# A change to a kernel

A Trainium2 kernel in raw Bass. Each change is traced through the code before it is run; then its result is given, and at the end why.

## The inputs

From the reference program:

~~~python
kernel_name = 'mk_seq_postln_d2_jaxref_r8_812db2'
~~~

The reference program's inputs, by name, type and shape:

~~~text
L0_attn_x: float32 [4, 512, 512]
L0_attn_wq: float32 [512, 4096]
L0_attn_wk: float32 [512, 1024]
L0_attn_wv: float32 [512, 1024]
L0_attn_wo: float32 [4096, 512]
L0_ffn_w12: float32 [1024, 512]
L0_ffn_b12: float32 [1024]
L0_ffn_w3: float32 [512, 512]
L0_ffn_b3: float32 [512]
L1_attn_w_attn: float32 [512, 1536]
L1_attn_b_attn: float32 [1536]
L1_attn_w_proj: float32 [512, 512]
L1_attn_b_proj: float32 [512]
L1_ffn_w12: float32 [1024, 512]
L1_ffn_b12: float32 [1024]
L1_ffn_w3: float32 [512, 512]
L1_ffn_b3: float32 [512]
~~~

## The kernel

This version passes the check below. Parts that the changes do not touch are left out, as marked.

~~~python
import numpy as np
import concourse.bass as bass
from concourse import mybir
from contextlib import ExitStack
P = 128
BATCH, SEQ, HID = 4, 512, 512
U = 2
HALVES = BATCH // U
TT = SEQ // P
HC = HID // P
GROUPS, QH, HD = 8, 4, 128
L0_SCALE = float(HD) ** -0.5
STEPS = GROUPS * U
H1, D1 = 32, 16
CH = HID // P
HPC = P // D1
TRI = TT * (TT + 1) // 2
# ... lines 18 to 21 left out
def build(nc, x, wq, wkv, wo, w12, b12, w3, wc, battn, wproj, bias_rows, rope, mask0, rel, slopes, ident, headmask, out):
# ... lines 23 to 25 left out
    with ctx:
        def sb(name, shape, dt=f32):
            return ctx.enter_context(nc.sbuf_tensor(name, shape, dt))
        def sem(name):
            return ctx.enter_context(nc.semaphore(name))
        stage = sb("stage", [P, 2, 1024])
        w_h = {s: sb(f"w{s}_h", [P, HC * 512], f32r) for s in ("q0", "q1", "o", "kv")}
        w_l = {s: sb(f"w{s}_l", [P, HC * 512], f32r) for s in ("q0", "q1", "o", "kv")}
        xn = sb("xn", [P, U, TT, HID])
        xT_h = sb("xT_h", [P, U, HC, SEQ], f32r)
        xT_l = sb("xT_l", [P, U, HC, SEQ], f32r)
# ... lines 37 to 40 left out
        v_hl = sb("v_hl", [P, 2, 2, TT, P], f32r)
# ... lines 42 to 53 left out
        work = sb("work", [P, 5, 512])
# ... lines 55 to 58 left out
        ident_t = sb("ident_t", [P, P])
# ... lines 60 to 68 left out
        stats = sb("stats", [P, TT, 6])
        meanvar = sb("meanvar", [P, TT, 2])
        newton = sb("newton", [P, 4, TT])
        bank = [ctx.enter_context(nc.psum_tensor(f"bank{i}", [P, 512], f32)) for i in range(8)]
        A, S, T, O = bank[0:2], bank[2:4], bank[4:6], bank[6:8]
# ... lines 74 to 83 left out
        s_x = [sem(f"x_loaded{u}") for u in range(U)]
        s_store = [sem(f"out_stored{u}") for u in range(U)]
        s_bias = sem("bias_row_loaded")
        s_bias_used = sem("bias_row_used")
        s_biased = sem("residual_biased")
        s_ln = sem("layernorm_done")
        s_tr_done = sem("transposed_x")
        s_tr = [sem(f"xT_bank_full{i}") for i in range(2)]
        s_tr_h = sem("xT_high_done")
        s_xT = sem("xT_ready")
        s_tr_free = [sem(f"xT_bank_free{i}") for i in range(2)]
# ... lines 95 to 101 left out
        s_o_free = [sem(f"out_bank_free{i}") for i in range(2)]
# ... lines 103 to 125 left out
        s_d_free = [sem(f"ffn_down_bank_free{i}") for i in range(2)]
# ... lines 127 to 138 left out
        s1_exp = sem("l1_exp_done")
        s1_t = [sem(f"l1_transpose_bank_full{i}") for i in range(2)]
        s1_pT_h = sem("l1_pT_high_done")
        s1_pT = sem("l1_pT_ready")
# ... lines 143 to 148 stand in the diff
        s1_pr = sem("l1_proj_full")
        s1_pr_free = sem("l1_proj_used")
        c_dve = sem("vector_chain")
        N_CONST = 9
        s_seen = {e: sem(f"wait_passed_{e}") for e in ("dve", "pool", "pe")}
        def free(eng, s, uses):
            eng.wait_ge(s, uses + 1)
# ... lines 156 to 160 left out
        def _(sp):
            def load_x(hf, u):
                if hf > 0:
                    sp.wait_ge(s_store[u], 16 * hf)
                sp.dma_start(xn[:, u, :, :], x[hf * U + u]).then_inc(s_x[u], 16)
            def store(hf, u):
                sp.wait_ge(s_ln, hf * 8 + 7 + u)
                sp.dma_start(out[hf * U + u], xn[:, u, :, :]).then_inc(s_store[u], 16)
            def load(m, src, cols):
                for i in range(2):
                    free(sp, s_stage_free[i], m)
                    sp.dma_start(stage[:, i, 0:cols // 2], src[:, i * (cols // 2):(i + 1) * (cols // 2)]) \
                        .then_inc(s_stage[i], 16)
            def load_bias(k, row):
                free(sp, s_bias_used, k)
                sp.dma_start(bias_t[:, :], bias_rows[row]).then_inc(s_bias, 16)
            for s in (*s_stage_free, s_bias_used):
                sp.sem_inc(s, 1)
            sp.dma_start(ident_t[:, :], ident).then_inc(s_ident, 16)
# ... lines 180 to 186 left out
            for hf in range(HALVES):
# ... lines 188 to 217 left out
                for k in range(6):
                    load(m + 7 + k, wc[(2 + k) % CH], 1536)
# ... lines 220 to 222 left out
            for u in range(U):
                store(HALVES - 1, u)
            for u in range(U):
                sp.wait_ge(s_store[u], 16 * HALVES)
        @block.gpsimd
        def _(pool):
            def split(m, slot, fill, cols, also=()):
                free(pool, s_w_free[slot], fill)
                for name, val in also:
                    free(pool, s_w_free[name], val)
                key = {"kv0": "kv", "kv1": "kv", "m": "kv"}.get(slot, slot)
                off = 1024 if slot == "kv1" else 0
                for i in range(2):
# ... lines 236 to 238 left out
                    pool.sem_inc(s_seen["pool"], 1)
                    nc.gpsimd.tensor_copy(w_h[key][:, part], src).then_inc(s_split, 1)
                    pool.wait_ge(s_split, 2 * m + i + 1)
                    low = nc.gpsimd.tensor_tensor(w_l[key][:, part], src, word(w_h[key][:, part]), ALU.subtract)
                    low.then_inc(s_stage_free[i], 1)
# ... lines 244 to 259 stand in the diff
                f = {s: hf * FILLS[s] for s in FILLS}
                with pool.Fori(0, GROUPS // 2) as g2:
                    m = hf * SLABS + g2 * 6
                    for p in range(2):
# ... lines 264 to 269 left out
                split(m + 2, "o", f["o"] + 8, 2048)
                split(m + 3, "m", f["m"], 1536, also=[("kv0", f["kv0"] + 4), ("kv1", f["kv1"] + 4)])
                add_bias(hf, 0, 1)
# ... lines 273 to 280 stand in the diff
                add_bias(hf, 2, 3)
        def three(out_ap, ah, al, bh, bl, first=True, last=True, skip=False):
            nc.tensor.matmul(out_ap, ah, bh, start=first, stop=False, skip_group_check=skip)
            nc.tensor.matmul(out_ap, ah, bl, start=False, stop=False, skip_group_check=skip)
            return nc.tensor.matmul(out_ap, al, bh, start=False, stop=last, skip_group_check=skip)
        def project(out_ap, key, width, col, u, off=0):
            for c in range(HC):
                a = off + c * width + col
                last = three(out_ap, w_h[key][:, a:a + P], w_l[key][:, a:a + P],
                             xT_h[:, u, c, :], xT_l[:, u, c, :], c == 0, c == HC - 1)
            return last
        def down(out_ap, key, t):
            for c in range(4):
                last = three(out_ap, aT_h[:, c, t * P:(t + 1) * P], aT_l[:, c, t * P:(t + 1) * P],
                             w_h[key][:, c * 512:(c + 1) * 512], w_l[key][:, c * 512:(c + 1) * 512],
                             c == 0, c == 3)
            return last
        Q_BANK = ((1, 0), (1, 1), (0, 2), (1, 2))
# ... lines 299 to 303 left out
        def rows_use(c):
            return 5 * c + 8 if c + 1 < CH else 5 * CH - 1
        @block.tensor
        def _(pe):
            pe.wait_ge(s_ident, 16)
            def transpose_x(hf, st, u):
                if st == 0:
                    pe.wait_ge(s_x[u], hf * 16 + 16)
                else:
                    pe.wait_ge(s_ln, hf * 8 + (st - 1) * 2 + u + 1)
                for c in range(HC):
                    free(pe, s_tr_free[c % 2], (hf * 8 + st * 2 + u) * 2 + c // 2)
                    for t in range(TT):
                        last = nc.tensor.transpose(T[c % 2][:, t * P:(t + 1) * P], xn[:, u, t, c * P:(c + 1) * P],
                                                   ident_t[:, :])
# ... lines 319 to 324 stand in the diff
                def k():
                    pe.wait_ge(s_w[f"kv{p}"], hf * FILLS["kv0"] + g + 1)
                    free(pe, s_a_free[0], 3 * n)
                    project(A[0][:, :], "kv", 256, 0, u, off=1024 * p).then_inc(s_a[0], 1)
                def v():
                    free(pe, s_a_free[0], 3 * n + 1)
                    project(A[0][:, :], "kv", 256, P, u, off=1024 * p).then_inc(s_a[0], 1)
                def kv_used():
                    if u == 1:
                        pe.wait_ge(s_a[0], 3 * n + 2)
                        pe.sem_inc(s_w_free[f"kv{p}"], 1)
                def q(h):
                    if h == 0:
                        pe.wait_ge(s_w[f"q{p}"], hf * FILLS[f"q{p}"] + g + 1)
                    b, use = Q_BANK[h]
                    free(pe, s_a_free[b], 3 * n + use)
                    project(A[b][:, :], f"q{p}", 512, h * P, u).then_inc(s_a[b], 1)
                def q_used():
                    if u == 1:
                        pe.wait_ge(s_a[1], 3 * n + 3)
                        pe.sem_inc(s_w_free[f"q{p}"], 1)
                def scores(n, h, u):
# ... lines 347 to 349 left out
                    for i in range(TT):
                        if i % 2 == 0:
                            free(pe, s_s_free[i // 2], 4 * n + h)
                        lo = P if i == 0 else 0
                        k0 = (i - 1) * P + lo
                        last = three(S[i // 2][:, (i % 2) * 256 + lo:(i % 2) * 256 + 256],
                                     q_h[:, h % 2, i * P:(i + 1) * P], q_l[:, h % 2, i * P:(i + 1) * P],
                                     k_h[:, u, k0:(i + 1) * P], k_l[:, u, k0:(i + 1) * P])
                        if i % 2 == 1:
                            last.then_inc(s_s[i // 2], 1)
                def transposes(n, h):
                    pe.wait_ge(s_p, 4 * n + h + 1)
                    for b in range(2):
                        free(pe, s_t_free[b], (5 * n + h + (h > 0)) if b == 0 else (4 * n + h))
                        for k, (i, j) in enumerate(T_BLOCKS[b]):
                            c0 = (j - i + 1) * P
                            last = nc.tensor.transpose(T[b][:, k * P:(k + 1) * P],
                                                       probs[:, h % 2, i, c0:c0 + P], ident_t[:, :])
                        last.then_inc(s_t[b], 1)
                def v_transposes():
                    pe.wait_ge(s_vT, n + 1)
                    free(pe, s_t_free[0], 5 * n + 1)
                    for t in range(TT):
                        last = nc.tensor.transpose(T[0][:, t * P:(t + 1) * P], work[:, 4, t * P:(t + 1) * P],
                                                   ident_t[:, :])
                    last.then_inc(s_t[0], 1)
                def pv(n, h, u):
# ... lines 377 to 380 left out
                    free(pe, s_o_free[b], 4 * n + h // 2)
                    for j in range(TT):
                        w = 2 * P if j < 3 else P
                        seg = slice(j * 2 * P, j * 2 * P + w)
                        last = three(O[b][:, j * P:j * P + w], v_hl[:, u, 0, j, :], v_hl[:, u, 1, j, :],
                                     pT_h[:, h % 2, seg], pT_l[:, h % 2, seg], j == 0, j == 3, skip=True)
                    last.then_inc(s_o[b], 1)
                def wo_tile(n, t):
# ... lines 389 to 392 left out
                    free(pe, s_o_free[b], 4 * n + 2 + t // 2)
                    down(O[b][:, :], "o", t).then_inc(s_o[b], 1)
                def wo_used(n):
                    if ub == 1:
                        pe.wait_ge(s_o[1], 4 * n + 4)
                        pe.sem_inc(s_w_free["o"], 1)
                if front:
                    k()
                if back:
                    pv(n1, 1, ub)
                if front:
                    q(0)
                if back:
                    transposes(n1, 3)
                    pv(n1, 2, ub)
                if front:
                    v()
                    q(1)
                if back:
                    pv(n1, 3, ub)
                if front:
# ... lines 414 to 416 left out
                if back:
                    wo_tile(n1, 0)
                if front:
# ... lines 420 to 423 left out
                if back:
                    wo_tile(n1, 1)
                if front:
                    scores(n, 2, u)
                    v_transposes()
                    q(3)
                    transposes(n, 1)
                if back:
                    wo_tile(n1, 2)
                if front:
                    q_used()
                if back:
                    wo_tile(n1, 3)
                if front:
# ... lines 438 to 440 left out
                if back:
                    wo_used(n1)
            def ffn_up(hf, layer, u, ms):
                f = hf * 4 + layer * 2 + u
                pe.wait_ge(s_xT, (hf * 8 + (2 * layer + 1) * 2 + u) * 4 + 4)
                if layer == 1:
                    free(pe, s1_pr_free, hf * 8 + 8)
                for m in ms:
# ... lines 449 to 452 left out
                    free(pe, s_h_free[m % 2], 2 * f + m // 2)
# ... lines 454 to 456 left out
                    if m % 2 == 1 and u == 1:
                        pe.wait_ge(s_h[1], 2 * f + m // 2 + 1)
                        pe.sem_inc(s_w_free[key], 1)
            def ffn_down(hf, layer, u):
# ... lines 461 to 463 left out
                for t in range(TT):
                    free(pe, s_d_free[t % 2], 2 * f + t // 2)
                    down(O[t % 2][:, :], "o", t).then_inc(s_d[t % 2], 1)
                if u == 1:
                    pe.wait_ge(s_d[1], 2 * f + 2)
                    pe.sem_inc(s_w_free["o"], 1)
            def l1_batch(a0, hf, u):
                def project_chunk(c, col, width=384):
                    return project(O[c % 2][:, :], "q0" if c % 2 else "kv", width, col * P, u)
                def k(c):
                    slot = ("m", "q0")[c % 2]
                    pe.wait_ge(s_w[slot], hf * FILLS[slot] + u * 2 + (1, 6)[c % 2] + c // 2)
                    free(pe, s1_nat, a0 + max(c - 1, 0))
                    project_chunk(c, 1).then_inc(s1_prep, 1)
                def q(c):
                    pe.wait_ge(s1_raw, 3 * (a0 + c) + 1)
                    project_chunk(c, 0).then_inc(s1_prep, 1)
                def v(c):
                    pe.wait_ge(s1_raw, 3 * (a0 + c) + 2)
                    project_chunk(c, 2).then_inc(s1_prep, 1)
                def v_transposes(c):
                    pe.wait_ge(s1_raw, 3 * (a0 + c) + 3)
                    pe.sem_inc(s_w_free[("m", "q0")[c % 2]], 1)
                    for t in range(TT):
                        last = nc.tensor.transpose(O[c % 2][:, t * P:(t + 1) * P], work[:, 4, t * P:(t + 1) * P],
                                                   ident_t[:, :])
                    last.then_inc(s1_prep, 1)
                def reciprocal_rows(c):
                    b = O[(c + 1) % 2]
                    pe.wait_ge(s1_recip, a0 + c + 1)
# ... lines 494 to 500 stand in the diff
                def scores(H, i):
                    c, k = divmod(H, HPC)
                    par, r = divmod(k, 4)
                    if i == Q_ORDER[0] and k == 0:
                        pe.wait_ge(s1_k, a0 + c + 1)
                    if i == Q_ORDER[0] and r == 0:
                        pe.wait_ge(s1_q, 2 * (a0 + c) + par + 1)
                    if i == Q_ORDER[0] and H > 0:
                        pe.wait_ge(s1_exp, 4 * (a0 * HPC + H - 1) + 1)
# ... lines 510 to 514 left out
                def transposes(H, j):
                    Hg = a0 * HPC + H
# ... lines 517 to 520 left out
                    for i in range(j, TT):
                        p0 = (i * (i + 1) // 2 + j) * P
                        last = nc.tensor.transpose(T[j % 2][:, (i - j) * P:(i - j + 1) * P],
                                                   probs1[:, H % 2, p0:p0 + P], ident_t[:, :])
                    last.then_inc(s1_t[j % 2], 1)
                def pv(H, j):
                    c, k = divmod(H, HPC)
                    Hg = a0 * HPC + H
                    if j == 0:
                        pe.wait_ge(s1_vone, Hg + 2)
                        if k == 0:
                            free(pe, s1_rows, a0 + c)
# ... lines 533 to 535 left out
                    last = three(O[c % 2][:, j * P:512], vo[0][:, j, :], vo[1][:, j, :],
                                 pT1_h[:, off:off + w], pT1_l[:, off:off + w], k == 0 and j == 0,
                                 k == HPC - 1 and j == TT - 1, skip=True)
                    if j == TT - 1:
                        last.then_inc(s1_pv, 1)
# ... lines 541 to 543 left out
                v_transposes(0)
                free(pe, s1_pr_free, a0)
                for i in Q_ORDER:
                    scores(0, i)
                for H in range(H1):
                    c, k8 = divmod(H, HPC)
# ... lines 550 to 553 left out
                    if k8 == 0 and c:
# ... lines 555 to 557 left out
                    if H > 0:
                        pv(H - 1, 3)
                    transposes(H, 1)
                    if ahead:
# ... lines 562 to 569 stand in the diff
                            transposes(H, 3)
                        if H == H1 - 1 and j == 1:
                            reciprocal_rows(c)
                pv(H1 - 1, 3)
            for s in (*s_tr_free, *s_a_free, *s_s_free, *s_t_free, *s_o_free, *s_h_free, *s_d_free, s1_nat, s1_rows,
                      s1_pr_free, s1_pv, s1_pv):
                pe.sem_inc(s, 1)
            with pe.Fori(0, HALVES) as hf:
                n0 = hf * STEPS
                transpose_x(hf, 0, 0)
                pe.wait_ge(s_xT, hf * 32 + 4)
                def other_batch():
                    transpose_x(hf, 0, 1)
                    pe.wait_ge(s_xT, hf * 32 + 8)
# ... lines 584 to 586 left out
                l0_step(n0 + 3, hf, 0, 1, 1, True, True)
                with pe.Fori(1, GROUPS // 2) as g2:
                    for s in range(4):
                        l0_step(n0 + g2 * 4 + s, hf, g2, s // 2, s % 2, True, True)
# ... lines 591 to 597 stand in the diff
                    ffn_up(hf, layer, 1, (0, 1))
                    ffn_down(hf, layer, 0)
                    ffn_up(hf, layer, 1, (2, 3))
                    if layer == 0:
# ... lines 602 to 611 stand in the diff
                    for t in range(TT):
                        down(bank[t][:, :], "o", t).then_inc(s1_pr, 1)
                pe.wait_ge(s1_pr, hf * 8 + 8)
                pe.sem_inc(s_w_free["o"], 1)
                ffn(1)
        @block.scalar
        def _(act):
            def copy(dst, src):
                return nc.scalar.activation(dst, src, ACT.Copy)
            def transpose_x(hf, st, u):
                for c in range(HC):
                    act.wait_ge(s_tr[c % 2], (hf * 8 + st * 2 + u) * 2 + c // 2 + 1)
                    copy(xT_h[:, u, c, :], T[c % 2][:, :]).then_inc(s_tr_h, 1)
            def l0_step(n, u, front, back, between=None):
                n1 = n - 1 if back else None
                ub = 1 - u
                def swap(item):
                    b, use = (0, 0) if item == 0 else Q_BANK[item - 1]
                    sbuf = item % 2
                    sidx = (3 * n + item // 2) if sbuf == 0 else (2 * n + item // 2)
                    act.wait_ge(s_a[b], 3 * n + use + 1)
                    free(act, s_swap_free[sbuf], sidx)
                    copy(work[0:64, sbuf, :], A[b][64:128, :])
                    copy(work[64:128, sbuf, :], A[b][0:64, :]).then_inc(s_swap[sbuf], 1)
                def high(item):
                    dst = k_h[:, u, :] if item == 0 else q_h[:, (item - 1) % 2, :]
                    act.wait_ge(s_rot, 5 * n + item + 1)
                    copy(dst, work[:, 2 + item % 2, :]).then_inc(s_rot_h, 1)
                def v_copy():
                    act.wait_ge(s_a[0], 3 * n + 2)
                    copy(work[:, 4, :], A[0][:, :]).then_inc(s_vT, 1)
                    act.wait_ge(s_vT, n + 1)
                    act.sem_inc(s_a_free[0], 1)
                def exps(n, h):
                    for i in range(TT):
# ... lines 647 to 652 left out
                def pT_high(n, h):
                    for b in range(2):
                        act.wait_ge(s_t[b], (5 * n + 1 + h + (h > 0)) if b == 0 else (4 * n + h + 1))
                        w = len(T_BLOCKS[b]) * P
                        copy(pT_h[:, h % 2, b * 512:b * 512 + w], T[b][:, 0:w]).then_inc(s_pT_h, 1)
                def v_high():
                    act.wait_ge(s_t[0], 5 * n + 2)
                    copy(v_hl[:, u, 0, :, :], T[0][:, :].rearrange("p (t d) -> p t d", d=P)).then_inc(s_v_h, 1)
                def aT_high(n, h):
                    act.wait_ge(s_o[h % 2], 4 * n + h // 2 + 1)
                    copy(aT_h[:, h, :], O[h % 2][:, :]).then_inc(s_aT_h, 1)
                if front:
                    swap(0)
                    high(0)
                if back:
                    aT_high(n1, 1)
                if front:
                    swap(1)
                    high(1)
                if back:
                    pT_high(n1, 3)
                    aT_high(n1, 2)
                if front:
                    v_copy()
                    swap(2)
                if back:
                    aT_high(n1, 3)
                if front:
# ... lines 681 to 696 left out
            def ffn_tanh(hf, layer, u, m):
                f = hf * 4 + layer * 2 + u
                act.wait_ge(s_h[m % 2], 2 * f + m // 2 + 1)
                if m >= 2:
                    act.wait_ge(s_g, 4 * f + m - 1)
                nc.scalar.activation(work[:, m % 2, :], (A, S)[m % 2][0][:, :], ACT.Tanh, scale=0.5,
                                     bias=hb12_t[:, layer, m:m + 1]).then_inc(s_tanh, 1)
# ... lines 704 to 710 stand in the diff
                        act.wait_ge(s1_aT, a0 + max(c - 1, 0) + 1)
                    nc.scalar.activation(work[:, buf, :], O[c % 2][:, :], ACT.Identity,
                                         bias=battn_t[:, col * CH + c:col * CH + c + 1]).then_inc(s1_raw, 1)
                    act.wait_ge(s1_raw, 3 * (a0 + c) + k + 1)
                def k_prep(c):
                    raw(c, 0, 1, 3)
                    copy(k_h[:, c % 2, :], work[:, 3, :]).then_inc(s1_kh, 1)
                def q_prep(c):
                    raw(c, 1, 0, 2)
                def q_high(c, e):
                    nc.scalar.activation(q_h[:, e, :], work[:, 2, :], ACT.Copy,
# ... lines 722 to 724 left out
                def v_high(c):
                    act.wait_ge(s1_prep, 5 * a0 + prep_use(c) + 4)
                    act.wait_ge(s1_vone, HPC * (a0 + c) + 1)
                    copy(v_hl[:, 0, 0, :, :], O[c % 2][:, :].rearrange("p (t d) -> p t d", d=P)).then_inc(s1_vh, 1)
                def rows_copy(c):
                    act.wait_ge(s1_prep, 5 * a0 + rows_use(c) + 1)
                    if c == CH - 1:
                        act.wait_ge(s1_aT, a0 + c + 1)
                    copy(work[:, 4, :], O[(c + 1) % 2][:, :]).then_inc(s1_rows, 1)
                def aT_high(c):
                    act.wait_ge(s1_nat, a0 + c + 2)
                    copy(aT_h[:, c, :], work[:, 4, :]).then_inc(s1_aT_h, 1)
                def table(H):
# ... lines 738 to 740 left out
                    nc.scalar.activation(work[:, H % 2, :], rel_t[:, :], ACT.Copy,
                                         scale=slopes_t[:, h:h + 1]).then_inc(s1_tab, 1)
                def exp(H, i):
# ... lines 744 to 747 left out
                    act.wait_ge(s1_masked, 4 * (a0 * HPC + H) + Q_ORDER.index(i) + 1)
# ... lines 749 to 752 left out
                def pT_high(H, j):
                    off, w = PT_UNIT[j]
                    act.wait_ge(s1_t[j % 2], 2 * (a0 * HPC + H) + j // 2 + 1)
                    copy(pT1_h[:, off:off + w], T[j % 2][:, 0:w]).then_inc(s1_pT_h, 1)
# ... lines 757 to 766 left out
                for H in range(H1):
                    c, k8 = divmod(H, HPC)
                    ahead = H + 1 < H1
                    pT_high(H, 0)
                    if k8 == 0 and c:
# ... lines 772 to 776 left out
                        exp(H + 1, Q_ORDER[1])
                    pT_high(H, 2)
                    if ahead:
                        exp(H + 1, Q_ORDER[2])
# ... lines 781 to 786 stand in the diff
                        if k8 == 3:
                            q_prep(c + 1)
                            q_high(c + 1, 0)
                        if k8 == 4:
                            v_prep(c + 1)
                        if k8 == 6:
# ... lines 793 to 796 left out
                    if c + 1 < CH and k8 == 6:
# ... lines 798 to 800 left out
                aT_high(CH - 1)
            for s in s_swap_free:
                act.sem_inc(s, 1)
            with act.Fori(0, HALVES) as hf:
# ... lines 805 to 812 left out
                    for s in range(4):
                        l0_step(n0 + g2 * 4 + s, s % 2, True, True)
                l0_step(n0 + STEPS, 0, False, True)
# ... lines 816 to 822 stand in the diff
                    gated_high(f0, 0)
                    ffn_tanh(hf, layer, 0, 2)
                    gated_high(f0, 1)
# ... lines 826 to 833 left out
                    ffn_tanh(hf, layer, 1, 2)
                    ffn_tanh(hf, layer, 1, 3)
                    gated_high(f1, 2)
# ... lines 837 to 845 stand in the diff
            count = [0]
            def link(ins):
                count[0] += 1
# ... lines 849 to 854 left out
            def low(dst, src, high):
                return nc.vector.tensor_tensor(dst, src, word(high), ALU.subtract)
            def transpose_x(hf, st, u):
                for c in range(HC):
                    dve.wait_ge(s_tr_h, (hf * 8 + st * 2 + u) * 4 + c + 1)
                    low(xT_l[:, u, c, :], T[c % 2][:, :], xT_h[:, u, c, :]).then_inc(s_xT, 1)
                    dve.wait_ge(s_xT, (hf * 8 + st * 2 + u) * 4 + c + 1)
                    dve.sem_inc(s_tr_free[c % 2], 1)
            def l0_step(n, u, front, back, between=None):
                n1 = n - 1 if back else None
                ub = 1 - u
                def rotate(item):
# ... lines 867 to 869 left out
                    rot = work[:, 2 + item % 2, :]
                    dve.wait_ge(s_swap[sbuf], sidx + 1)
                    nc.vector.tensor_tensor(rot, A[b][:, :], cos_t[:, :], ALU.mult).then_inc(s_a_free[b], 1)
                    link(nc.vector.tensor_tensor(work[:, sbuf, :], work[:, sbuf, :], sin_t[:, :], ALU.mult))
                    nc.vector.tensor_tensor(rot, rot, work[:, sbuf, :], ALU.add).then_inc(s_rot, 1)
                    dve.wait_ge(s_rot, 5 * n + item + 1)
                    dve.sem_inc(s_swap_free[sbuf], 1)
                def rot_low(item):
                    dve.wait_ge(s_rot_h, 5 * n + item + 1)
                    rot = work[:, 2 + item % 2, :]
                    if item == 0:
                        low(k_l[:, u, :], rot, k_h[:, u, :]).then_inc(s_k, 1)
                    else:
                        q = (item - 1) % 2
                        low(q_l[:, q, :], rot, q_h[:, q, :]).then_inc(s_q, 1)
                def mask(n, h):
                    for i in range(TT):
                        lo = P if i == 0 else 0
                        col = (h % 2) * 4 + i
                        if i % 2 == 0:
                            dve.wait_ge(s_s[i // 2], 4 * n + h + 1)
                            dve.sem_inc(s_seen["dve"], 1)
# ... lines 892 to 895 left out
                        if i % 2 == 1:
                            dve.wait_ge(s_masked, 16 * n + 4 * h + i + 1)
                            dve.sem_inc(s_s_free[i // 2], 1)
                def normalise(n, h):
                    c0 = (h % 2) * 4
                    dve.wait_ge(s_exp, 16 * n + 4 * h + 4)
                    link(nc.vector.reciprocal(recips[:, c0:c0 + 4], sums[:, 0, c0:c0 + 4]))
                    for i in range(TT):
                        lo = P if i == 0 else 0
                        p = probs[:, h % 2, i, lo:256]
                        last = nc.vector.tensor_scalar(p, p, recips[:, c0 + i:c0 + i + 1], None, ALU.mult)
                    last.then_inc(s_p, 1)
                def pT_low(n, h):
                    for b in range(2):
# ... lines 910 to 912 left out
                        last = low(pT_l[:, h % 2, seg], T[b][:, 0:w], pT_h[:, h % 2, seg])
                        last.then_inc(s_t_free[b], 1)
                    free(dve, s_t_free[1], 4 * n + h + 1)
                    dve.sem_inc(s_pT, 1)
                def v_low():
                    dve.wait_ge(s_v_h, n + 1)
                    low(v_hl[:, u, 1, :, :], T[0][:, :].rearrange("p (t d) -> p t d", d=P),
                        v_hl[:, u, 0, :, :]).then_inc(s_v, 1)
                    dve.wait_ge(s_v, n + 1)
                    dve.sem_inc(s_t_free[0], 1)
                def aT_low(n, h):
                    dve.wait_ge(s_aT_h, 4 * n + h + 1)
                    low(aT_l[:, h, :], O[h % 2][:, :], aT_h[:, h, :]).then_inc(s_aT, 1)
                    dve.wait_ge(s_aT, 4 * n + h + 1)
                    dve.sem_inc(s_o_free[h % 2], 1)
                def accumulate(n, u, t):
                    dve.wait_ge(s_o[t % 2], 4 * n + 3 + t // 2)
                    nc.vector.tensor_tensor(xn[:, u, t, :], O[t % 2][:, :], xn[:, u, t, :], ALU.add)\
                        .then_inc(s_o_free[t % 2], 1)
                restart()
                if front:
                    rotate(0)
# ... lines 935 to 953 stand in the diff
                    normalise(n, 0)
                    rotate(3)
                    mask(n, 1)
# ... lines 957 to 960 left out
                if back:
                    accumulate(n1, ub, 0)
                if front:
                    normalise(n, 1)
                    v_low()
                if back:
                    accumulate(n1, ub, 1)
                if front:
                    mask(n, 2)
                    rotate(4)
                if back:
                    accumulate(n1, ub, 2)
                if front:
                    rot_low(4)
                    normalise(n, 2)
                    pT_low(n, 1)
                if back:
# ... lines 978 to 990 stand in the diff
                var, y, y2, z = (newton[:, k, :] for k in range(4))
                link(nc.vector.tensor_scalar(var, meanvar[:, :, 1], EPS, None, ALU.add))
                link(nc.vector.tensor_scalar(y.bitcast(i32), var.bitcast(i32), 1, None, ALU.logical_shift_right))
                link(nc.vector.tensor_scalar(y.bitcast(i32), y.bitcast(i32), -1.0, RSQRT_MAGIC, ALU.mult, ALU.add))
                for _ in range(3):
# ... lines 996 to 1005 stand in the diff
                e = work[:, m % 2, :]
                g = work[:, 2 + m % 2, :]
                dve.wait_ge(s_tanh, 4 * f + m + 1)
# ... lines 1009 to 1011 left out
                                               ALU.add, ALU.mult).then_inc(s_g, 1)
                dve.wait_ge(s_g, 4 * f + m + 1)
                dve.sem_inc(s_h_free[m % 2], 1)
# ... lines 1015 to 1035 stand in the diff
                def q_low(c, e):
                    dve.wait_ge(s1_qh, 2 * (a0 + c) + e + 1)
                    nc.vector.scalar_tensor_tensor(q_l[:, e, :], work[:, 2, :], headmask_t[:, e:e + 1],
                                                   word(q_h[:, e, :]), ALU.mult, ALU.subtract).then_inc(s1_q, 1)
                def v_low(c):
                    dve.wait_ge(s1_vh, a0 + c + 1)
                    low(v_hl[:, 0, 1, :, :], O[c % 2][:, :].rearrange("p (t d) -> p t d", d=P),
# ... lines 1043 to 1047 left out
                def v_head(H):
                    c, k = divmod(H, HPC)
                    vo = v_one[H % 2]
                    dve.wait_ge(s1_pv, a0 * HPC + H + 1)
                    for part in range(2):
                        nc.vector.tensor_copy(head_columns(vo[part], H - 2), zeros[:, 0:TT * D1].rearrange("p (t e) -> p t e", e=D1))
                    if k == 0:
                        dve.wait_ge(s1_v, a0 + c + 1)
                    for part in range(2):
                        last = nc.vector.tensor_copy(head_columns(vo[part], H), word(head_columns(v_hl[:, 0, part, :, :], H)))
                    last.then_inc(s1_vone, 1)
                def mask(H, i):
                    Hg = a0 * HPC + H
# ... lines 1061 to 1065 left out
                    dve.sem_inc(s_seen["dve"], 1)
                    nc.vector.tensor_tensor_reduce(
                        out=probs1[:, H % 2, p0:p0 + w], in0=bank[i][:, 0:w], in1=work[:, H % 2, 512 - w:512],
                        scale=-1.0, scalar=BIG, op0=ALU.add, op1=ALU.min,
                        accum_out=negmax[:, nm:nm + 1]).then_inc(s1_masked, 1)
                def pT_low(H, j):
                    off, w = PT_UNIT[j]
                    dve.wait_ge(s1_pT_h, 4 * (a0 * HPC + H) + j + 1)
                    low(pT1_l[:, off:off + w], T[j % 2][:, 0:w], pT1_h[:, off:off + w]).then_inc(s1_pT, 1)
                def reciprocals(c):
                    dve.wait_ge(s1_exp, 4 * HPC * (a0 + c + 1))
                    link(nc.vector.reciprocal(recips[:, :], sums[:, c % 2, :]))
                    nc.vector.tensor_copy(work[:, 3, :].rearrange("p (s e) -> p s e", e=D1),
                                          recips[:, :].unsqueeze(2).to_broadcast([P, 32, D1])).then_inc(s1_recip, 1)
                def normalise(c):
                    dve.wait_ge(s1_pv, HPC * (a0 + c + 1) + 2)
                    dve.wait_ge(s1_rows, a0 + c + 2)
                    nc.vector.tensor_tensor(work[:, 4, :], O[c % 2][:, :], work[:, 4, :], ALU.mult).then_inc(s1_nat, 1)
                def aT_low(c):
                    dve.wait_ge(s1_aT_h, a0 + c + 1)
                    low(aT_l[:, c, :], work[:, 4, :], aT_h[:, c, :]).then_inc(s1_aT, 1)
# ... lines 1087 to 1093 left out
                for H in range(H1):
                    c, k8 = divmod(H, HPC)
# ... lines 1096 to 1104 left out
                    if k8 == 7 and c + 1 < CH:
# ... lines 1106 to 1109 left out
                    if ahead:
                        mask(H + 1, Q_ORDER[3])
                        if k8 == 7:
                            reciprocals(c)
                        v_head(H + 1)
                    if k8 == 0 and c:
                        normalise(c - 1)
                    if k8 == 1 and c:
                        aT_low(c - 1)
                    if c + 1 < CH:
                        if k8 == 2:
                            k_low(c + 1)
                        if k8 == 3:
# ... lines 1123 to 1128 stand in the diff
            def l1_residual(hf, u):
                dve.wait_ge(s_biased, hf * 24 + 8 + u * 4 + 4)
                for t in range(TT):
# ... lines 1132 to 1140 stand in the diff
                dve.sem_inc(s, 1)
            with dve.Fori(0, HALVES) as hf:
                restart()
                n0 = hf * STEPS
# ... lines 1145 to 1151 left out
                with dve.Fori(1, GROUPS // 2) as g2:
                    for s in range(4):
                        l0_step(n0 + g2 * 4 + s, s % 2, True, True)
                    restart()
# ... lines 1156 to 1165 stand in the diff
                    for m in range(1, 4):
                        ffn_gate(hf, layer, 0, m)
                        gated_low(hf, layer, 0, m - 1)
                    gated_low(hf, layer, 0, 3)
                    ffn_gate(hf, layer, 1, 0)
                    ffn_gate(hf, layer, 1, 1)
                    ffn_residual(hf, layer, 0)
# ... lines 1173 to 1175 left out
                    ffn_layernorm(hf, layer, 0)
                    ffn_gate(hf, layer, 1, 2)
                    ffn_gate(hf, layer, 1, 3)
                    gated_low(hf, layer, 1, 2)
                    gated_low(hf, layer, 1, 3)
# ... lines 1181 to 1198 stand in the diff
                restart()
SLABS = 24 + 15
def kernel(**inputs):
    import concourse.bacc as bacc
# ... lines 1203 to 1206 left out
    arrays = {"x": np.ascontiguousarray(g["L0_attn_x"].reshape(BATCH, TT, P, HID).transpose(0, 2, 1, 3))}
# ... lines 1208 to 1218 left out
    arrays["wc"] = np.stack([slab(np.concatenate([wa[:, k * HID + c * P:k * HID + (c + 1) * P] for k in range(3)], 1))
                             for c in range(CH)])
# ... lines 1221 to 1243 left out
    out = nc.dram_tensor("out", (BATCH, P, TT, HID), mybir.dt.float32, kind="ExternalOutput").ap()
# ... lines 1245 to 1247 left out
~~~

## The check

Each version is built for the chip and then run in the instruction-level simulator with its race detector on. The run must end, and the outputs must be finite and agree with the reference within bounds. A version can fail by a data race, a semaphore race, a deadlock, NaN or inf, wrong values, a read of memory that it has not written, or a refusal by the build. The simulator fills memory that was never written with NaN and refuses most reads of bytes that still belong to an earlier tile.

## Change 1, to the kernel above

~~~diff
--- before.py
+++ after.py
@@ -143,6 +143,7 @@
         s1_pv = sem("l1_head_pv_done")
         s1_recip = sem("l1_reciprocals_ready")
         s1_rows = sem("l1_reciprocal_rows_copied")
+        s1_xcols = sem("other_batch_columns_copied")
         s1_nat = sem("l1_out_normalised")
         s1_aT_h = sem("l1_aT_high_done")
         s1_aT = sem("l1_aT_ready")
@@ -244,16 +245,17 @@
                     if i == 1:
                         free(pool, s_stage_free[1], m + 1)
                         pool.sem_inc(s_w[slot], 1)
-            def add_bias(hf, k, stage_no):
+            def add_bias(hf, k, stage_no, us=range(U)):
                 pool.wait_ge(s_bias, hf * 48 + 16 * k + 16)
-                for u in range(U):
+                for u in us:
                     pool.wait_ge(s_tr_done, hf * 8 + stage_no * 2 + u + 1)
                     bc = bias_t[:, :]
                     for t in range(TT):
                         last = nc.gpsimd.tensor_tensor(xn[:, u, t, :], xn[:, u, t, :], bc, ALU.add)
                         last.then_inc(s_biased, 1)
-                pool.wait_ge(s_biased, hf * 24 + k * 8 + 8)
-                pool.sem_inc(s_bias_used, 1)
+                if us[-1] == U - 1:
+                    pool.wait_ge(s_biased, hf * 24 + k * 8 + 8)
+                    pool.sem_inc(s_bias_used, 1)
             for s in s_w_free.values():
                 pool.sem_inc(s, 1)
             with pool.Fori(0, HALVES) as hf:
@@ -273,8 +275,10 @@
                 split(m + 4, "q0", f["q0"] + 5, 1536)
                 split(m + 5, "q1", f["q1"] + 5, 2048)
                 split(m + 6, "o", f["o"] + 9, 2048)
-                add_bias(hf, 1, 2)
+                add_bias(hf, 1, 2, (0,))
                 for k in range(6):
+                    if k == 2:
+                        add_bias(hf, 1, 2, (1,))
                     split(m + 7 + k, ("m", "q0")[k % 2], f["m"] + 1 + k // 2 if k % 2 == 0 else f["q0"] + 6 + k // 2, 1536)
                 split(m + 13, "q0", f["q0"] + 9, 2048)
                 split(m + 14, "o", f["o"] + 10, 2048)
@@ -319,6 +323,20 @@
                     last.then_inc(s_tr[c % 2], 1)
                 pe.wait_ge(s_tr[1], (hf * 8 + st * 2 + u) * 2 + 2)
                 pe.sem_inc(s_tr_done, 1)
+            def transpose_other(hf, u, c):
+                use = hf * 8 + 5 + u
+                pe.wait_ge(s1_xcols, (hf * 2 + u) * HC + c + 1)
+                if c == 0:
+                    free(pe, s1_nat, hf * 8 + u * 4 + CH - 1)
+                else:
+                    pe.wait_ge(s_xT, use * 4 + c)
+                for t in range(TT):
+                    last = nc.tensor.transpose(O[0][:, t * P:(t + 1) * P], work[:, 2 + c % 2, t * P:(t + 1) * P],
+                                               ident_t[:, :])
+                last.then_inc(s_tr[c % 2], 1)
+                if c == HC - 1:
+                    pe.wait_ge(s_tr[1], use * 2 + 2)
+                    pe.sem_inc(s_tr_done, 1)
             def l0_step(n, hf, g, p, u, front, back, between=None):
                 n1 = n - 1 if back else None
                 pb, ub = (p if u == 1 else 1 - p), 1 - u
@@ -494,7 +512,7 @@
                     if c < CH - 1:
                         pe.wait_ge(s1_v, a0 + c + 2)
                     else:
-                        free(pe, s1_nat, a0 + c)
+                        pe.wait_ge(s_xT, (hf * 8 + 6 + u) * 4)
                     for t in range(TT):
                         last = nc.tensor.transpose(b[:, t * P:(t + 1) * P], work[:, 3, t * P:(t + 1) * P], ident_t[:, :])
                     last.then_inc(s1_prep, 1)
@@ -562,8 +580,11 @@
                         scores(H + 1, Q_ORDER[2])
                         scores(H + 1, Q_ORDER[3])
                     transposes(H, 2)
-                    if c + 1 < CH and 2 <= k8 <= 5:
-                        (k, q, v, v_transposes)[k8 - 2](c + 1)
+                    if 2 <= k8 <= 5:
+                        if c + 1 < CH:
+                            (k, q, v, v_transposes)[k8 - 2](c + 1)
+                        else:
+                            transpose_other(hf, u, k8 - 2)
                     for j in range(3):
                         pv(H, j)
                         if j == 0:
@@ -591,7 +612,8 @@
                 l0_step(n0 + STEPS, hf, GROUPS // 2, 0, 0, False, True)
                 def ffn(layer):
                     st = 2 * layer + 1
-                    transpose_x(hf, st, 0)
+                    if layer == 0:
+                        transpose_x(hf, st, 0)
                     ffn_up(hf, layer, 0, (0, 1))
                     transpose_x(hf, st, 1)
                     ffn_up(hf, layer, 0, (2, 3))
@@ -602,10 +624,8 @@
                         transpose_x(hf, 2, 0)
                     ffn_down(hf, layer, 1)
                 ffn(0)
-                transpose_x(hf, 2, 1)
-                pe.wait_ge(s_xT, (hf * 8 + 6) * 4)
-                pe.sem_inc(s_seen["pe"], 1)
                 with pe.Fori(0, U) as u:
+                    pe.wait_ge(s_xT, (hf * 8 + 5 + u) * 4)
                     l1_batch(hf * 8 + u * 4, hf, u)
                     pe.wait_ge(s1_aT, hf * 8 + u * 4 + 5)
                     pe.wait_ge(s_w["o"], hf * FILLS["o"] + 10)
@@ -704,7 +724,7 @@
             def gated_high(f, m):
                 act.wait_ge(s_g, 4 * f + m + 1)
                 copy(aT_h[:, m, :], work[:, 2 + m % 2, :]).then_inc(s_g_h, 1)
-            def l1_batch(a0):
+            def l1_batch(a0, hf, u):
                 def raw(c, k, col, buf):
                     act.wait_ge(s1_prep, 5 * a0 + prep_use(c) + k + 1)
                     if k == 2:
@@ -781,6 +801,9 @@
                         exp(H + 1, Q_ORDER[3])
                     if k8 == 1 and c:
                         aT_high(c - 1)
+                    if c == CH - 1 and 2 <= k8 <= 5:
+                        act.wait_ge(s_tr[k8 % 2], (hf * 8 + 5 + u) * 2 + (k8 - 2) // 2 + 1)
+                        copy(xT_h[:, 1 - u, k8 - 2, :], O[0][:, :]).then_inc(s_tr_h, 1)
                     if c + 1 < CH:
                         if k8 == 2:
                             k_prep(c + 1)
@@ -816,7 +839,8 @@
                 def ffn(layer):
                     st = 2 * layer + 1
                     f0, f1 = (hf * 4 + layer * 2 + u for u in range(U))
-                    transpose_x(hf, st, 0)
+                    if layer == 0:
+                        transpose_x(hf, st, 0)
                     ffn_tanh(hf, layer, 0, 0)
                     ffn_tanh(hf, layer, 0, 1)
                     transpose_x(hf, st, 1)
@@ -837,9 +861,8 @@
                     gated_high(f1, 3)
                 ffn(0)
                 transpose_x(hf, 2, 0)
-                transpose_x(hf, 2, 1)
                 with act.Fori(0, U) as u:
-                    l1_batch(hf * 8 + u * 4)
+                    l1_batch(hf * 8 + u * 4, hf, u)
                 ffn(1)
         @block.vector
         def _(dve):
@@ -935,19 +958,25 @@
                     rot_low(0)
                 if back:
                     aT_low(n1, 1)
+                if not front:
+                    free(dve, s_o_free[1], 4 * n1)
+                    ln_stats(0, (0, 1))
                 if front:
                     rotate(1)
                     rot_low(1)
                 if back:
                     pT_low(n1, 3)
+                    if not front:
+                        ln_stats(0, (2, 3))
                     aT_low(n1, 2)
+                if not front:
+                    ln_rsqrt()
                 if front:
                     rotate(2)
                 if back:
                     aT_low(n1, 3)
                 if not front:
-                    free(dve, s_o_free[1], 4 * n1)
-                    layernorm(0)
+                    ln_apply(0)
                 if front:
                     rot_low(2)
                     mask(n, 0)
@@ -978,13 +1007,14 @@
                     accumulate(n1, ub, 3)
                 if front:
                     mask(n, 3)
+                    normalise(n, 3)
                     aT_low(n, 0)
                     pT_low(n, 2)
-                    normalise(n, 3)
-            def layernorm(u, taken=0):
-                for t in range(taken, TT):
+            def ln_stats(u, tiles):
+                for t in tiles:
                     last = nc.vector.bn_stats(stats[:, t, :], xn[:, u, t, :])
                 link(last)
+            def ln_rsqrt():
                 for t in range(TT):
                     last = nc.vector.bn_aggr(meanvar[:, t, :], stats[:, t, :])
                 link(last)
@@ -996,10 +1026,15 @@
                     link(nc.vector.tensor_tensor(y2, y, y, ALU.mult))
                     link(nc.vector.scalar_tensor_tensor(z, y2, -0.5, var, ALU.mult, ALU.mult))
                     link(nc.vector.scalar_tensor_tensor(y, z, 1.5, y, ALU.add, ALU.mult))
+            def ln_apply(u):
                 for t in range(TT):
                     last = nc.vector.tensor_scalar(xn[:, u, t, :], xn[:, u, t, :], meanvar[:, t, 0:1],
                                                    newton[:, 1, t:t + 1], ALU.subtract, ALU.mult)
                 last.then_inc(s_ln, 1)
+            def layernorm(u, taken=0):
+                ln_stats(u, range(taken, TT))
+                ln_rsqrt()
+                ln_apply(u)
             def ffn_gate(hf, layer, u, m):
                 f = hf * 4 + layer * 2 + u
                 b = (A, S)[m % 2]
@@ -1015,21 +1050,21 @@
             def gated_low(hf, layer, u, m):
                 dve.wait_ge(s_g_h, 4 * (hf * 4 + layer * 2 + u) + m + 1)
                 low(aT_l[:, m, :], work[:, 2 + m % 2, :], aT_h[:, m, :]).then_inc(s_gT, 1)
-            def ffn_residual(hf, layer, u):
+            def ffn_residual(hf, layer, u, take_stats=True):
                 f = hf * 4 + layer * 2 + u
                 dve.wait_ge(s_biased, hf * 24 + layer * 16 + u * 4 + 4)
                 for t in range(TT):
                     dve.wait_ge(s_d[t % 2], 2 * f + t // 2 + 1)
                     nc.vector.tensor_tensor(xn[:, u, t, :], O[t % 2][:, :], xn[:, u, t, :], ALU.add)\
                         .then_inc(s_d_free[t % 2], 1)
-                    if t > 0:
+                    if t > 0 and take_stats:
                         free(dve, s_d_free[(t - 1) % 2], 2 * f + (t - 1) // 2 + 1)
                         nc.vector.bn_stats(stats[:, t - 1, :], xn[:, u, t - 1, :])
             def ffn_layernorm(hf, layer, u):
                 f = hf * 4 + layer * 2 + u
                 free(dve, s_d_free[1], 2 * f + 2)
                 layernorm(u, TT - 1)
-            def l1_batch(a0):
+            def l1_batch(a0, hf, u):
                 def k_low(c):
                     dve.wait_ge(s1_kh, a0 + c + 1)
                     low(k_l[:, c % 2, :], work[:, 3, :], k_h[:, c % 2, :]).then_inc(s1_k, 1)
@@ -1123,6 +1158,27 @@
                             q_low(c + 1, 0)
                         if k8 == 6:
                             q_low(c + 1, 1)
+                    if c == 0:
+                        if k8 == 2:
+                            free(dve, s1_pr_free, hf * 8 + u * 4)
+                            dve.sem_inc(s_seen["dve"], 1)
+                            ln_stats(1 - u, range(TT))
+                        if k8 == 3:
+                            ln_rsqrt()
+                        if k8 == 4:
+                            ln_apply(1 - u)
+                    if c == CH - 1 and 1 <= k8 <= 4:
+                        if k8 == 1:
+                            dve.wait_ge(s_ln, hf * 8 + 4 + u)
+                            dve.sem_inc(s_seen["dve"], 1)
+                        nc.vector.tensor_copy(work[:, 2 + (k8 - 1) % 2, :].rearrange("p (t k) -> p t k", k=P),
+                                              xn[:, 1 - u, :, (k8 - 1) * P:k8 * P]).then_inc(s1_xcols, 1)
+                    if c == CH - 1 and 2 <= k8 <= 5:
+                        use = (hf * 8 + 5 + u) * 4 + k8 - 2
+                        dve.wait_ge(s_tr_h, use + 1)
+                        low(xT_l[:, 1 - u, k8 - 2, :], O[0][:, :], xT_h[:, 1 - u, k8 - 2, :]).then_inc(s_xT, 1)
+                        dve.wait_ge(s_xT, use + 1)
+                        dve.sem_inc(s_tr_free[k8 % 2], 1)
                     pT_low(H, 3)
                 normalise(CH - 1)
                 aT_low(CH - 1)
@@ -1132,9 +1188,6 @@
                     dve.wait_ge(s1_pr, hf * 8 + u * 4 + t + 1)
                     nc.vector.tensor_tensor(xn[:, u, t, :], bank[t][:, :], xn[:, u, t, :], ALU.add)\
                         .then_inc(s1_pr_free, 1)
-                free(dve, s1_pr_free, hf * 8 + u * 4 + 4)
-                dve.sem_inc(s_seen["dve"], 1)
-                layernorm(u)
             nc.vector.memset(zeros[:, :], 0.0).then_inc(s_zero, 1)
             dve.wait_ge(s_zero, 1)
             for s in (s1_vone, s1_aT):
@@ -1156,10 +1209,12 @@
                 l0_step(n0 + STEPS, 0, False, True)
                 def ffn(layer):
                     st = 2 * layer + 1
-                    transpose_x(hf, st, 0)
                     if layer == 0:
+                        transpose_x(hf, st, 0)
                         free(dve, s_o_free[1], 4 * (n0 + STEPS))
-                        layernorm(1)
+                    else:
+                        free(dve, s1_pr_free, hf * 8 + 8)
+                    layernorm(1)
                     restart()
                     ffn_gate(hf, layer, 0, 0)
                     transpose_x(hf, st, 1)
@@ -1181,18 +1236,18 @@
                     restart()
                     if layer == 0:
                         transpose_x(hf, 2, 0)
-                    ffn_residual(hf, layer, 1)
-                    ffn_layernorm(hf, layer, 1)
-                    if layer == 0:
-                        transpose_x(hf, 2, 1)
+                    ffn_residual(hf, layer, 1, layer == 1)
+                    if layer == 1:
+                        ffn_layernorm(hf, layer, 1)
                 ffn(0)
+                free(dve, s_d_free[1], 2 * (hf * 4 + 1) + 2)
                 restart()
                 for vo in v_one:
                     for part in vo:
                         for t in range(TT):
                             nc.vector.tensor_copy(part[:, t, :], zeros[:, :])
                 with dve.Fori(0, U) as u:
-                    l1_batch(hf * 8 + u * 4)
+                    l1_batch(hf * 8 + u * 4, hf, u)
                     l1_residual(hf, u)
                     restart()
                 ffn(1)
~~~

### Trace

1. Hunks in order.
 - A new semaphore `s1_xcols`.
 - Pool `add_bias` takes `us`; row 1 is split into u=0 early and u=1 at k==2 of the six splits.
 - PE `transpose_other` writes O[0] from `work[:, 2/3]`.
 - `reciprocal_rows` for the last chunk waits on `s_xT` instead of `s1_nat`.
 - `transpose_other` is called at chunk 3, k8 2..5.
 - PE `ffn` skips `transpose_x(hf, 3, 0)`. PE `transpose_x(hf, 2, 1)` and its waits go; `s_xT >= (hf*8+5+u)*4` comes in.
 - ACT copies O[0] to xT_h of batch 1-u.
 - DVE: layernorm is split in three and interleaved in the l0 tail; `normalise(n, 3)` moves up; layernorms move into `l1_batch`; column copies and lows are added; `ffn_residual` may skip stats; `l1_residual` drops its layernorm.

2. Counts of `s_ln` for hf=0. The l0 tail gives 1, `layernorm(1)` 2, `ffn_layernorm(0,0,0)` 3, batch 0 chunk 0 gives 4, batch 1 chunk 0 gives 5, and `layernorm(1)` in ffn(1) gives 6. The new wait `hf * 8 + 4 + u` is 4, then 5. PE `transpose_x(hf, 3, 1)` wants 6. All agree.

3. Counts of `s_tr`, `s_xT` and `s_tr_done`. `use = hf*8+5+u` is 5 (stage 2, u=1) and 6 (stage 3, u=0). Column c increments `s_tr[c%2]` to use*2+c//2+1, which is the value ACT waits for. DVE waits `s_tr_h` at use*4+c+1. `s_tr_done` runs 6, 7, then 8 in ffn(1). These match.

4. Does `work[:, 2]` or `work[:, 3]` get overwritten while read? k8=1 copies column 0 to slot 2, and k8=2 copies column 1 to slot 3, then does the low of column 0 after `s_tr_h`. k8=3 rewrites slot 2, after that low, which follows ACT, which follows PE's transpose of column 0. k8=4 rewrites slot 3 after the low of column 1. Slot 3's earlier reader, `reciprocal_rows(2)`, precedes ACT's `s1_rows`, for which `normalise(2)` waits at k8=0. Slot 2's last ACT reader precedes `q_low(3, 1)` through `s1_qh`. Closed.

5. Is O[0] free in chunk 3? There pv accumulates into O[1]. O[0] held chunk 2, and `free(pe, s1_nat, hf * 8 + u * 4 + CH - 1)` asks a0+4, reached with `normalise(2)`. Columns 1..3 wait `s_xT` at use*4+c, so the previous low is done. `reciprocal_rows(3)` waits (hf*8+6+u)*4, the value after column 3's low. Ordered.

6. Can these hang? At H=26 PE waits `s1_xcols` 1, which DVE issues in H=25 after `v_head(26)`; that needs `s1_pv` 27 for hf=0, u=0: two initial increments plus pv 0..24, and pv(24,3) is issued by PE in H=25. At H=27 PE needs the low of H=26, which needs ACT's copy after `exp(27, Q_ORDER[3])`, which needs a mask placed earlier in DVE's H=26. No cycle.

7. Pool: splits k=0,1 are chunks 2 and 3 of batch 0, so both are queued before the u=1 bias blocks on `s_tr_done` 6. k=2 on serves batch 1. Where SP loads the third bias row is in left-out lines, so nothing is claimed there. The bias write to xn[1] follows `s_tr_done`, hence all four column copies.

8. DVE rewrites. Layernorm of batch 1 now starts after `free(dve, s_d_free[1], 2 * (hf * 4 + 1) + 2)`, i.e. the t=3 add; VectorE is strict FIFO in the Trainium skill's queue description, and the wait on the last add covers earlier ones, as the l0 tail relies on with `s_o_free[1]`. In the l0 tail `ln_stats(0, ...)` moves only behind the same wait. `free(dve, s1_pr_free, hf * 8 + u * 4)` covers the residual of batch 0 at u=1. `normalise(n, 3)` still waits `s_exp`.

9. Removed waits on PE. The old code ran `transpose_x(hf, 2, 1)` before batch 0. It waited `s_ln` at hf*8+4, and that layernorm came after `ffn_residual(hf, 0, 1)`; then came `s_xT` 24. What did this protect besides xT? PE's last work in ffn(0) is `ffn_down(hf, 0, 1)` into `O[t % 2]`: t=2 into O[0], t=3 into O[1]. DVE reads them in `ffn_residual`: `xn[:, u, t, :], O[t % 2][:, :]`, releasing with `s_d_free[t % 2]`.

10. What does PE wait for now before touching O[0]? With f=1, `free(pe, s_d_free[0], 2*f+1)` at t=2 proves only DVE's t=0 read; t=3 proves t=1. After the loop, `pe.wait_ge(s_d[1], 2 * f + 2)` is PE's own increment. Next is `s_xT >= 20`, raised by DVE `transpose_x(hf, 2, 0)`, which stands before `ffn_residual(hf, layer, 1, layer == 1)` in DVE's program. So 20 is reached before DVE reads t=2.

11. Then the batch opens. Lines 541 to 543 are left out, ahead of `v_transposes(0)`; the printed body of `k(0)` waits `s_w["m"]`, a Pool split issued before `add_bias(hf, 0, 1)`, and `free(pe, s1_nat, a0 + max(c - 1, 0))`, at a0=0 a wait for 1, met by the initial increment. `project_chunk(0, 1)` then writes `O[c % 2]` = O[0] with start set. `q(0)` waits `s1_raw`, raised by ACT from that same projection, and `v(0)` waits for its next count, raised from `q(0)`'s projection, so they cannot come first, and neither orders DVE's read.

12. Does anything else order DVE's t=2 read of O[0] before that write? The `s_d_free` wait of the change is on DVE alone. `Fori` on PE is a per-engine loop here. `free(pe, s1_pr_free, a0)` is trivial at a0=0 and comes after the projections. Nothing printed closes it. The 12 matmuls of t=3 probably give DVE time to finish, but that is timing, not order. The Trainium skill's PSUM page asks for semaphores per bank and quadrant, and TensorE writing while VectorE reads is its collision pair.

13. The start of batch 1 is safer: PE waited `s1_aT` at a0+5 before wo, after `normalise(3)` and `aT_low(3)`. In ffn(1), `ffn_up` waits `s1_pr_free` hf*8+9, which covers banks 0..3.

14. Weighing: the new transposes, semaphores and reuse of `work` hold. The removed `transpose_x(hf, 2, 1)` also held PE off O[0] until the second FFN residual was read, and no printed line takes its place. Forecast: the race detector reports the PE write of O[0] in `k(0)` of the first batch against DVE's read in `ffn_residual`. The doubt is whether the three unseen lines hold such a wait.

Verdict before the run: it fails with a data race (chance of passing: 14 in 100).

### Result

The version failed with a data race.

~~~text
PsumBankConflict: PSUM bank conflict (core 0): PE WRITE(bank6) and the earlier DVE READ(bank6) both use PSUM bank 6, partitions 0-31, and nothing orders them: the earlier instruction is DVE instruction #1557 and engine PE is only synchronized with DVE instructions through #1556.
Prior Instruction I-12481 : DVE TensorTensor wait:S[ffn_down_bank_full0]>=R[DVE_tmp_12478] out=[dt.float32@xn_set+3072:[[4096, 128], [1, 512]]] in=[dt.float32@bank6_set:[[512, 128], [1, 512]], dt.float32@xn_set+3072:[[4096, 128], [1, 512]]] op=AluOpType.add  update:S[ffn_down_bank_free0]++1
Current Instruction I-4463 :  PE Matmult out=[dt.float32@bank6_set:[[512, 128], [1, 512]]] in=[dt.float32r@xT_h_set:R[PE_tmp_4461][[4096, 128], [1, 512]], dt.float32r@wkv_h_set+128:[[2048, 128], [1, 128]]] start_tensor_calc=True stop_tensor_calc=False tile_size=(128, 128) tile_position=(0, 0) 
~~~

## Trying a fix

Steps 9 to 12 found this fault: bank6 is O[0], DVE #1557 waiting on `ffn_down_bank_full0` is the t=2 read in `ffn_residual`, and I-4463 is the first matmul of `k(0)`. PE must wait for both `s_d_free` counts, `hf * 8 + 4` uses, before the batch loop.

~~~diff
--- before.py
+++ after.py
@@ -625,4 +625,7 @@
                     ffn_down(hf, layer, 1)
                 ffn(0)
+                for i in range(2):
+                    free(pe, s_d_free[i], 2 * (hf * 4 + 1) + 2)
+                pe.sem_inc(s_seen["pe"], 1)
                 with pe.Fori(0, U) as u:
                     pe.wait_ge(s_xT, (hf * 8 + 5 + u) * 4)
~~~

The t=2 and t=3 adds bring the two semaphores to exactly `hf * 8 + 5`, so PE cannot write O[0] or O[1] before both reads. Those adds need only finished down projections and an earlier bias, so no cycle arises, and the next increments follow in ffn(1). The main risk is hidden: if the third bias row is loaded before the six slabs in left-out SP lines, the split `add_bias` could deadlock. Passing seems likely. Chance of passing: 83 in 100.

The patched version passed the check.

The pass confirms that the two waits close the conflict, in the simulator; it was not run on a chip. The patch cures the fault. "must wait for both" is too strong: `k(0)` writes O[0], which `s_d_free[0]` alone covers, and `scores(0, i)` waits for `s1_k`, queued on DVE behind the t=3 add, before chunk 1 takes O[1]. The second wait gives up `k(0)` overlapping that add. The restored `sem_inc` was not tested alone.

## Why change 1 failed

The rule of the message is that PE and DVE both use one PSUM bank and quadrant and nothing orders them; that of the Trainium skill's PSUM page is that TensorE writing and VectorE reading one bank and quadrant at once collide, without arbitration. Before the change, `transpose_x(hf, 2, 1)` protected the bank: it waited for `s_ln` at hf*8+4, which DVE raised after the residual.

A chip would be harmed where the two overlap; not run.

The trace in hindsight. The forecast was right. Steps 9 to 12 decided it, and they hold: the removed `transpose_x(hf, 2, 1)` and the `s_xT` 24 wait behind it had covered the t=2 read, and step 11 named the writer. Step 11 left open lines 541 to 543; the conflict shows that they hold no closing wait before `k(0)`'s first matmul. Step 12 took `Fori` on PE as a per-engine loop, and the message bears it out here. Step 4's place for `reciprocal_rows(2)` rests on left-out lines, and step 7 left the third bias row's load open; the patched version's pass settles both only for the simulator.

To carry over. When a change removes a transpose or other stage between two users of a PSUM bank, list every wait that left with it, and check that the next TensorE write to that bank is still ordered after the last VectorE or ScalarE access of it, not only after TensorE's own matmuls. The order may come through a chain of other waits.
